# A change to a kernel

A Trainium2 kernel in raw Bass. Each change is traced through the code before it is run; then its result is given, and at the end why.

## The inputs

From the reference program:

~~~python
kernel_name = 'mk_conv_preact_d2_conv_nchw512_r4_0ec2b3'
~~~

The reference program's inputs, by name, type and shape:

~~~text
x: float32 [8, 128, 16, 16]
L0_conv_w_qkv: float32 [384, 128]
L0_conv_w_gate: float32 [4, 128]
L0_conv_b_gate: float32 [4]
L1_conv_W_qkv: float32 [128, 128]
L1_conv_b_qkv: float32 [128]
L1_conv_W_proj: float32 [128, 128]
L1_conv_b_proj: float32 [128]
~~~

## The kernel

This version passes the check below. Parts that the changes do not touch are left out, as marked.

~~~python
from contextlib import ExitStack
import concourse.bass as bass
from concourse import mybir
P = 128
B, H, W = 8, 16, 16
N = H * W
DIL = (1, 2, 4, 8)
ND = len(DIL)
CD = P // ND
HEADS = 2
HD = CD // HEADS
KK = 9
PHASES = 2
SLOTS = B // PHASES
QP = N // 4
QR = H // 4
GC = 4
H1 = 4
HD1 = P // H1
# ... lines 20 to 31 stand in the diff
AX = mybir.AxisListType
W_QKV, W_GATE, W_1, W_1T, W_PT, W_B1, W_BP, W_B1R, W_BG, W_END = 0, 384, 388, 516, 644, 772, 773, 774, 902, 906
C_ID, C_GRP, C_RED, C_BLK, C_DIL, C_END = 0, 128, 256, 384, 512, 516
def columns(d, ci):
    co = (ci - 1) * d
    return max(0, -co), min(W, W - co), co
def pieces(s):
    d = DIL[s]
    if PAD[s]:
        return [(3, 0, 1, 0, 0, 0, d, H)]
    return [(1, 1, 0, 0, 0, 0, 0, H), (2, 0, 2, d, -d, 0, d, H - d)]
def row_offsets(s, j):
# ... lines 44 to 49 stand in the diff
    ro = (ri - 1) * DIL[s]
    return max(0, -ro), min(H, H - ro)
def view(t, offset, dims):
    return bass.AP(t, offset, [[t[:].ap[0][0], P]] + [list(x) for x in dims if x[1] > 1])
def build(nc, x, wpack, consts, selc, out):
    with ExitStack() as ctx:
        def sb(name, shape):
            return ctx.enter_context(nc.sbuf_tensor(name, shape, F32))
        def sem(name):
            return ctx.enter_context(nc.semaphore(name))
        xt = sb("xt", [P, B, N])
        xn = sb("xn", [P, B, N])
        wp = sb("wp", [P, W_END])
        cs = sb("cs", [P, C_END])
        sel = sb("sel", [P, 4, ND, P])
        q = sb("q", [P, ND, PHASES, N])
        k = [sb(f"k{s}", [P, PHASES, ROWS[s], W]) for s in range(ND)]
        v = [sb(f"v{s}", [P, PHASES, ROWS[s], W]) for s in range(ND)]
        qk = [sb(f"qk{s}", [P, KK, N]) for s in range(ND)]
        pv = [sb(f"pv{s}", [P, KK, N]) for s in range(ND)]
        acc = sb("acc", [P, PHASES, ND, N])
        shifted = sb("shifted", [P, KK, QP])
        expd = sb("expd", [P, KK, QP])
        prob = sb("prob", [P, PHASES, KK, QP])
        smax = sb("smax", [P, QP])
        ssum = sb("ssum", [P, QP])
        srec = sb("srec", [P, QP])
        bst = sb("bst", [P, B, 6])
        mv = sb("mv", [P, B, 2])
        msq = sb("msq", [P, B])
        gst = sb("gst", [P, B, 2])
        gsq = sb("gsq", [P, B])
        gvar = sb("gvar", [P, B])
# ... lines 83 to 88 stand in the diff
        gsh = sb("gsh", [P, PHASES, ND])
        gex = sb("gex", [P, PHASES, ND])
        gpick = sb("gpick", [P, PHASES, ND])
        gmax = sb("gmax", [P, PHASES])
        gsum = sb("gsum", [P, PHASES])
        grec = sb("grec", [P, PHASES])
# ... lines 95 to 117 stand in the diff
        sel_zeroed = sem("sel_zeroed")
        sel_loaded = sem("sel_loaded")
        halo_zeroed = sem("halo_zeroed")
        dve_settled = sem("dve_settled")
        mhalf_set = sem("mhalf_set")
        stats_ready = sem("stats_ready")
        gstats_ready = sem("gstats_ready")
        nbias_ready = sem("nbias_ready")
# ... lines 126 to 131 stand in the diff
        gexp_ready = sem("gexp_ready")
        proj_ready = sem("proj_ready")
        proj_copied = sem("proj_copied")
        qk_ready = sem("qk_ready")
        scores_ready = sem("scores_ready")
        shift_ready = sem("shift_ready")
        exp_ready = sem("exp_ready")
        prob_ready = sem("prob_ready")
# ... lines 140 to 145 stand in the diff
        pT_ready = sem("pT_ready")
        pT_copied = sem("pT_copied")
        att_ready = sem("att_ready")
        ashift_ready = sem("ashift_ready")
        aexp_ready = sem("aexp_ready")
        ablk_ready = sem("ablk_ready")
        mT_ready = sem("mT_ready")
        mT_copied = sem("mT_copied")
        mwT_ready = sem("mwT_ready")
        mwT_copied = sem("mwT_copied")
        fin_ready = sem("fin_ready")
# ... lines 157 to 167 stand in the diff
            xv = x.rearrange("b c n -> c b n")
            for i in range(4):
                sp.dma_start(xt[:, 2 * i:2 * i + 2, :], xv[:, 2 * i:2 * i + 2, :]).then_inc(x_loaded[i], 16)
            sp.wait_ge(sel_zeroed, 1)
# ... lines 172 to 180 stand in the diff
            nc.gpsimd.memset(mhalf[:], -0.5).then_inc(mhalf_set, 1)
            nc.gpsimd.memset(sel[:], 0.0).then_inc(sel_zeroed, 1)
            for s in range(ND):
                if PAD[s]:
                    for t in (k[s], v[s]):
                        for r in (0, PAD[s] + H):
                            last = nc.gpsimd.memset(t[:, :, r:r + PAD[s], :], 0.0)
            last.then_inc(halo_zeroed, 1)
            pool.wait_ge(var_ready, 1)
# ... lines 190 to 228 stand in the diff
                    dst = (k, v)[kind - 1][s][:, :, PAD[s]:PAD[s] + H, :]
                    nc.scalar.copy(dst, src.rearrange("p (h r c) -> p h r c", h=PHASES, c=W)).then_inc(proj_copied, 1)
            act.wait_ge(gshift_ready, 1)
            nc.scalar.activation(gex[:], gsh[:], ACT.Exp).then_inc(gexp_ready, 1)
            for ph in range(PHASES):
                act.wait_ge(shift_ready, ph + 1)
# ... lines 235 to 254 stand in the diff
            def link(ins):
                settled[0] += 1
                ins.then_inc(dve_settled, 1)
                dve.wait_ge(dve_settled, settled[0])
            for s, d in enumerate(DIL):
                t = qk[s][:].rearrange("p (a i) (r c) -> p a (i r) c", i=3, c=W)
                nc.vector.memset(t[:, 0, :, 0:d], 0.0)
                last = nc.vector.memset(t[:, 2, :, W - d:W], 0.0)
            link(last)
            for s, d in enumerate(DIL):
                if not PAD[s]:
                    t = qk[s][:].rearrange("p (a i) n -> p a i n", i=3)
# ... lines 267 to 285 stand in the diff
                link(nc.vector.tensor_tensor(gsq[:, bs], gst[:, bs, 0], gst[:, bs, 0], ALU.mult))
                nc.vector.scalar_tensor_tensor(out=gvar[:, bs], in0=gst[:, bs, 1], scalar=EPS, in1=gsq[:, bs],
                                               op0=ALU.add, op1=ALU.subtract).then_inc(var_ready, 1)
            def norm_bias(bs, g):
# ... lines 290 to 302 stand in the diff
                dst = pexp[:, ph, :].rearrange("p (i j h) -> p i j h", j=SLOTS, h=HEADS)
                nc.vector.tensor_copy(dst, view(pooled, ph, [[0, P // (SLOTS * HEADS)], [PHASES, SLOTS], [0, HEADS]])
                                      ).then_inc(pexp_ready, 1)
            def gate_shift():
                dve.wait_ge(glog_ready, 1)
                bg = wp[:, W_BG:W_BG + ND]
                link(nc.vector.tensor_tensor(glog[:], ps[:, ST, 32:32 + PHASES * ND].rearrange("p (h s) -> p h s", s=ND),
                                             view(wp, W_BG, [[0, PHASES], [1, ND]]), ALU.add))
                link(nc.vector.tensor_reduce(gmax[:], glog[:], AX.X, ALU.max))
                nc.vector.tensor_tensor(gsh[:], glog[:], view(gmax, 0, [[1, PHASES], [0, ND]]),
                                        ALU.subtract).then_inc(gshift_ready, 1)
            def gate_pick():
                dve.wait_ge(gexp_ready, 1)
                link(nc.vector.tensor_reduce(gsum[:], gex[:], AX.X, ALU.add))
                link(nc.vector.reciprocal(grec[:], gsum[:]))
# ... lines 318 to 337 stand in the diff
                if ph:
                    dve.wait_ge(exp_ready, ph)
                nc.vector.tensor_tensor(shifted[:], view(ps, 512 * SC, [[QP, KK], [1, QP]]),
                                        view(smax, 0, [[0, KK], [1, QP]]), ALU.subtract).then_inc(shift_ready, 1)
            def softmax_divide(ph):
                dve.wait_ge(exp_ready, ph + 1)
                link(nc.vector.tensor_reduce(ssum[:], view(expd, 0, [[1, QP], [QP, KK]]), AX.X, ALU.add))
                link(nc.vector.reciprocal(srec[:], ssum[:]))
                nc.vector.scalar_tensor_tensor(out=prob[:, ph, :, :], in0=expd[:], scalar=gate[:, ph:ph + 1],
                                               in1=view(srec, 0, [[0, KK], [1, QP]]), op0=ALU.mult, op1=ALU.mult
                                               ).then_inc(prob_ready, 1)
            def multiply_pv(ph, s, part):
                ci = CENTRE_FIRST[part]
                c = 12 * ph + 3 * s + part
                if c == 0:
                    dve.wait_ge(proj_copied, len(tiles))
                dve.wait_ge(spread_ready, c + 1)
                if ph and part == 0:
                    dve.wait_ge(added, ADDS * (s + 1))
                c0, c1, co = columns(DIL[s], ci)
                nc_ = c1 - c0
                for n, ri, dri, r0, dr, a0, da, rows in pieces(s):
                    o = view(pv[s], (3 * ci + ri) * N + r0 * W + c0, [[dri * N + dr * W, n], [W, rows], [1, nc_]])
                    if ci == 1 and n == 1:
                        o = view(acc, (ph * ND + s) * N, [[W, rows], [1, nc_]])
                    a = view(ps, 1024 * (c % 2) + 64 * r0 + W * ri + c0, [[W * dri + 64 * dr, n], [64, rows], [1, nc_]])
# ... lines 364 to 439 stand in the diff
                return nc.tensor.matmul(o, w, m, start=start, stop=stop)
# ... lines 441 to 468 stand in the diff
                    for j in range(4):
                        last = mm(ps[32 * j:32 * j + 32, bank, 0:(b - a) * QP].rearrange("p (o n) -> p o n", n=QP), w,
                                  qk[s][:, a:b, QP * j:QP * j + QP], start=(s == 0), stop=(s == ND - 1))
                last.then_inc(scores_ready, 1)
# ... lines 473 to 478 stand in the diff
                        pe.wait_ge(pv_ready, c - 1)
                    c0, c1, _ = columns(DIL[s], ci)
                    for j in range(4):
                        i0, i1 = row_offsets(s, j)
                        dims = lambda slot, row: [[slot, i1 - i0], [row, QR], [1, c1 - c0]]
                        o = view(ps, 1024 * (c % 2) + 64 * QR * j + W * i0 + c0, dims(W, 64))
# ... lines 485 to 560 stand in the diff
    from concourse.bass_utils import run_bass_kernel_spmd
    def get(name):
        return np.asarray(inputs[name])
    w1, b1 = get("L1_conv_W_qkv"), get("L1_conv_b_qkv")
    wpack = np.concatenate([
        get("L0_conv_w_qkv").T, get("L0_conv_w_gate").T, w1, w1.T, get("L1_conv_W_proj").T, b1[:, None],
        get("L1_conv_b_proj")[:, None], np.broadcast_to(b1, (P, P)), np.broadcast_to(get("L0_conv_b_gate"), (P, ND))],
        axis=1)
    p = np.arange(P)
    score = np.arange(32)
    head_of = 2 * (p // CD) + p % CD // HD
    reduce_ = np.zeros((P, ND, 32), np.float32)
    for s in range(ND):
        reduce_[p, s, 8 * s + head_of] = 1
    consts = np.concatenate([
        np.eye(P, dtype=np.float32), (p[:, None] // GC == p // GC).astype(np.float32) / GC, reduce_.reshape(P, -1),
        (p[:, None] // HD1 == p // HD1).astype(np.float32),
        (p[:, None] % 32 // 8 == np.arange(ND)).astype(np.float32)], axis=1)
    selc = np.zeros((32, ND, P), np.float32)
    for s in range(ND):
        selc[:, s, :] = score[:, None] == 8 * s + head_of
    arrays = {"x_dram": np.ascontiguousarray(get("x").reshape(B, P, N)),
# ... lines 583 to 585 left out
    args = [nc.dram_tensor(n, a.shape, mybir.dt.from_np(a.dtype), kind="ExternalInput").ap() for n, a in arrays.items()]
    out = nc.dram_tensor("out_dram", (B, P, N), F32, kind="ExternalOutput").ap()
    build(nc, *args, out)
    r = run_bass_kernel_spmd(nc, [arrays], core_ids=[0])
    return r.results[0]["out_dram"].reshape(B, P, H, W)
~~~

## The check

Each version is built for the chip and then run in the instruction-level simulator with its race detector on. The run must end, and the outputs must be finite and agree with the reference within bounds. A version can fail by a data race, a semaphore race, a deadlock, NaN or inf, wrong values, a read of memory that it has not written, or a refusal by the build. The simulator fills memory that was never written with NaN and refuses most reads of bytes that still belong to an earlier tile.

## Change 1, to the kernel above

~~~diff
--- before.py
+++ after.py
@@ -20,12 +20,21 @@
 PAD = [d if d < 4 else 0 for d in DIL]
 ROWS = [H + 2 * p for p in PAD]
 EPS = 1e-5
-ADDS = KK - 1
-CENTRE_FIRST = (1, 0, 2)
-SECOND_AFTER = (1, 2, 3, 5, 7, 8, 10)
-SECOND_PE = ((0, 1), (2, 3), (4,), (5, 6))
 SCALE0 = float(HD) ** -0.5
 SCALE1 = float(N) ** -0.5
+CENTRE_FIRST = (1, 0, 2)
+GB = 2
+GROUPS = B // GB
+NORM_ON_ACT = (1, 3, 5)
+DVE_BETWEEN = {8: ((0, 0),), 9: ((0, 1),), 10: ((1, 0),), 11: ((1, 1), (2, 0))}
+PE_BETWEEN = {2: ((0, 0), (0, 1)), 3: ((1, 0), (1, 1))}
+RSQRT_AFTER = ((1, 4), (1, 7))
+PE_CHAIN, DVE_CHAIN, ACT_CHAIN = (0, 2, 7, 9, 13, 15, 17), (1, 3, 5, 8, 10, 12, 18), (6, 11, 14, 16)
+START = (0, 2, 5, 8)
+def order(chain, between=()):
+    every = [(step, g) for step in range(len(chain)) for g in range(GROUPS)]
+    taken = [x for xs in dict(between).values() for x in xs]
+    return sorted((x for x in every if x not in taken), key=lambda x: (chain[x[0]] + START[x[1]], x[1]))
 F32 = mybir.dt.float32
 ALU = mybir.AluOpType
 ACT = mybir.ActivationFunctionType
@@ -44,6 +53,14 @@
     if PAD[s]:
         return 0, 3
     return (0 if QR * j >= DIL[s] else 1), (3 if QR * j + DIL[s] < H else 2)
+def additions(s):
+    pairs = [(3 * ci + 1, 3 * ci + ri) for ci, ri in ((1, 0), (0, 0), (1, 2), (0, 2), (2, 0))]
+    pairs += [(4, 1), (7, 8), (4, 7)]
+    after = [None, None, 0, 1, None, 3, 4, 6]
+    return [(t, a, f) for (t, a), f in zip(pairs, after)]
+ADDS = len(additions(0))
+ADD_NEEDS = (1, 2, 2, 2, 3, 3, 3, 3)
+POOL_SUMS = (ND, 2)
 def valid_rows(s, ri):
     if PAD[s]:
         return 0, H
@@ -83,6 +100,7 @@
         mhalf = sb("mhalf", [P, B])
         rstd = sb("rstd", [P, B])
         nbias = sb("nbias", [P, B])
+        warm = sb("warm", [P, 1])
         pooled = sb("pooled", [P, B])
         pexp = sb("pexp", [P, PHASES, P])
         glog = sb("glog", [P, PHASES, ND])
@@ -95,23 +113,23 @@
         gsel = sb("gsel", [P, PHASES])
         gate = sb("gate", [P, PHASES])
         x1 = sb("x1", [P, B, N])
-        xn1 = sb("xn1", [P, SLOTS, N])
-        pT = sb("pT", [P, SLOTS, 2, P])
-        amax = sb("amax", [P, SLOTS])
-        ash = sb("ash", [P, SLOTS, HD1])
-        aex = sb("aex", [P, SLOTS, HD1])
-        asum = sb("asum", [P, SLOTS])
-        arec = sb("arec", [P, SLOTS])
-        anorm = sb("anorm", [P, SLOTS, HD1])
-        ablk = sb("ablk", [P, SLOTS, P])
-        mT = sb("mT", [P, SLOTS, P])
-        mwT = sb("mwT", [P, SLOTS, P])
-        obias = sb("obias", [P, SLOTS])
-        ot = sb("ot", [P, B, N])
+        xn1 = sb("xn1", [P, GROUPS, GB, N])
+        pT = sb("pT", [P, GROUPS, GB * 2, P])
+        amax = sb("amax", [P, GROUPS, GB])
+        ash = sb("ash", [P, GROUPS, GB, HD1])
+        aex = sb("aex", [P, GROUPS, GB, HD1])
+        asum = sb("asum", [P, GROUPS, GB])
+        arec = sb("arec", [P, GROUPS, GB])
+        anorm = sb("anorm", [P, GROUPS, GB, HD1])
+        ablk = sb("ablk", [P, GROUPS, GB, P])
+        mT = sb("mT", [P, GROUPS, GB, P])
+        mwT = sb("mwT", [P, GROUPS, GB, P])
+        obias = sb("obias", [P, GROUPS, GB])
         ps = ctx.enter_context(nc.psum_tensor("ps", [P, 8, 512], F32))
         SC = 4
         ST = 7
-        LP, LS = 4, 6
+        PROJ_BANKS = (0, 1, 2, 3, 6)
+        FIRST_BANK, SECOND_BANK = (4, 6, 0, 2), (5, 7, 1, 3)
         x_loaded = [sem(f"x_loaded{i}") for i in range(4)]
         w_loaded = sem("w_loaded")
         c_loaded = sem("c_loaded")
@@ -126,6 +144,7 @@
         var_ready = sem("var_ready")
         rstd_ready = sem("rstd_ready")
         xn_ready = sem("xn_ready")
+        xn_act_ready = sem("xn_act_ready")
         pexp_ready = sem("pexp_ready")
         glog_ready = sem("glog_ready")
         gshift_ready = sem("gshift_ready")
@@ -140,6 +159,7 @@
         spread_ready = sem("spread_ready")
         pv_ready = sem("pv_ready")
         added = sem("added")
+        dve_added = sem("dve_added")
         restored = sem("restored")
         obias_ready = sem("obias_ready")
         xn1_ready = sem("xn1_ready")
@@ -157,11 +177,21 @@
         out_ready = sem("out_ready")
         out_stored = sem("out_stored")
         ident = cs[:, C_ID:C_ID + P]
-        xph = xt[:].rearrange("p (j h) n -> p h j n", h=PHASES)
-        x1ph = x1[:].rearrange("p (j h) n -> p h j n", h=PHASES)
-        mvph = mv[:].rearrange("p (j h) t -> p h j t", h=PHASES)
+        def group(g):
+            first = PHASES * GB * (g % 2) + g // 2
+            return slice(first, first + PHASES * (GB - 1) + 1, PHASES)
+        def batch(g, i):
+            return group(g).start + PHASES * i
         tiles = [(kind, s) for s in range(ND) for kind in (0, 1)] + [(2, s) for s in range(ND)]
-        PROJ_BANKS = 6
+        def operands(ph, s, n, target, slot):
+            ci, ri = divmod(slot, 3)
+            c0, c1, _ = columns(DIL[s], ci)
+            r0, r1 = valid_rows(s, ri)
+            def rect(t):
+                return t.rearrange("p (r c) -> p r c", c=W)[:, r0:r1, c0:c1]
+            o = rect(acc[:, ph, s, :] if target == 4 else pv[s][:, target, :])
+            a = rect(pv[s][:, 4, :]) if n == 0 and PAD[s] else o
+            return o, a, rect(pv[s][:, slot, :])
         block = ctx.enter_context(nc.Block())
         @block.sync
         def _(sp):
@@ -172,9 +202,9 @@
             for j in range(4):
                 sp.dma_start(sel[32 * j:32 * j + 32, j, :, :], selc).then_inc(sel_loaded, 16)
             for n in range(B):
-                b = PHASES * (n % SLOTS) + n // SLOTS
+                b = batch(n // GB, n % GB)
                 sp.wait_ge(out_ready, n + 1)
-                sp.dma_start(out[b], ot[:, b, :]).then_inc(out_stored, 16)
+                sp.dma_start(out[b], x1[:, b, :]).then_inc(out_stored, 16)
             sp.wait_ge(out_stored, 16 * B)
         @block.gpsimd
         def _(pool):
@@ -190,39 +220,39 @@
             pool.wait_ge(mhalf_set, 1)
             nc.gpsimd.tensor_tensor(rstd[:], gvar[:], mhalf[:], ALU.pow).then_inc(rstd_ready, 1)
             def rsqrt(g):
-                bs = slice(g - 1, B, PHASES)
-                pool.wait_ge(var_ready, g + 1)
-                nc.gpsimd.tensor_tensor(rstd[:, bs], gvar[:, bs], mhalf[:, bs], ALU.pow).then_inc(rstd_ready, 1)
-            def add(s, ph, n, slot, first=None):
-                ci, ri = divmod(slot, 3)
-                c0, c1, _ = columns(DIL[s], ci)
-                r0, r1 = valid_rows(s, ri)
-                def rect(t):
-                    return t.rearrange("p (r c) -> p r c", c=W)[:, r0:r1, c0:c1]
-                total = rect(acc[:, ph, s, :])
-                if n:
-                    pool.wait_ge(added, ADDS * (ND * ph + s) + n)
-                src = total if first is None else rect(pv[s][:, first, :])
-                nc.gpsimd.tensor_tensor(total, src, rect(pv[s][:, slot, :]), ALU.add).then_inc(added, 1)
+                pool.wait_ge(var_ready, g + 2)
+                nc.gpsimd.tensor_tensor(rstd[:, group(g)], gvar[:, group(g)], mhalf[:, group(g)],
+                                        ALU.pow).then_inc(rstd_ready, 1)
+            base = 0
             for ph in range(PHASES):
-                for s in range(ND):
-                    if ph == 1 and s == 1:
-                        rsqrt(1)
-                    n = 0
-                    for part, ci in enumerate(CENTRE_FIRST):
-                        pool.wait_ge(pv_ready, 12 * ph + 3 * s + part + 1)
-                        for slot in (3 * ci, 3 * ci + 2) if ci == 1 else (3 * ci, 3 * ci + 1, 3 * ci + 2):
-                            add(s, ph, n, slot, first=4 if n == 0 and PAD[s] else None)
-                            n += 1
-            rsqrt(2)
+                for s in range(POOL_SUMS[ph]):
+                    for n, (target, slot, after) in enumerate(additions(s)):
+                        chunk = 12 * ph + 3 * s + ADD_NEEDS[n]
+                        if n == 0 or ADD_NEEDS[n] > ADD_NEEDS[n - 1]:
+                            pool.wait_ge(pv_ready, chunk)
+                        if after is not None:
+                            pool.wait_ge(added, base + after + 1)
+                        o, a, b = operands(ph, s, n, target, slot)
+                        nc.gpsimd.tensor_tensor(o, a, b, ALU.add).then_inc(added, 1)
+                        if ph == 1 and (s, n) in RSQRT_AFTER:
+                            rsqrt(RSQRT_AFTER.index((s, n)))
+                    base += ADDS
+            for g in range(len(RSQRT_AFTER), GROUPS):
+                rsqrt(g)
         @block.scalar
         def _(act):
             act.dma_start(wp[:], wpack).then_inc(w_loaded, 16)
             act.dma_start(cs[:], consts).then_inc(c_loaded, 16)
+            act.wait_ge(mhalf_set, 1)
+            nc.scalar.activation(warm[:], mhalf[:, 0:1], ACT.Exp)
+            act.wait_ge(nbias_ready, 1)
+            for b in NORM_ON_ACT:
+                nc.scalar.activation(xn[:, b, :], xt[:, b, :], ACT.Identity, bias=nbias[:, b:b + 1],
+                                     scale=rstd[:, b:b + 1]).then_inc(xn_act_ready, 1)
             act.wait_ge(halo_zeroed, 1)
             for n, (kind, s) in enumerate(tiles):
                 act.wait_ge(proj_ready, n + 1)
-                src = ps[:, n % PROJ_BANKS, :]
+                src = ps[:, PROJ_BANKS[n % len(PROJ_BANKS)], :]
                 if kind == 0:
                     nc.scalar.copy(q[:, s, :, :], src.rearrange("p (h n) -> p h n", h=PHASES)).then_inc(proj_copied, 1)
                 else:
@@ -235,20 +265,26 @@
                 if ph:
                     act.wait_ge(prob_ready, ph)
                 nc.scalar.activation(expd[:], shifted[:], ACT.Exp, scale=SCALE0).then_inc(exp_ready, 1)
-            for ph in range(PHASES):
-                act.wait_ge(nbias_ready, ph + 2)
-                if ph:
-                    act.wait_ge(fin_ready, SLOTS * ph)
-                for j in range(SLOTS):
-                    b = PHASES * j + ph
-                    nc.scalar.activation(xn1[:, j, :], x1[:, b, :], ACT.Identity, bias=nbias[:, b:b + 1],
+            def norm(g):
+                act.wait_ge(nbias_ready, g + 2)
+                for i in range(GB):
+                    b = batch(g, i)
+                    nc.scalar.activation(xn1[:, g, i, :], x1[:, b, :], ACT.Identity, bias=nbias[:, b:b + 1],
                                          scale=rstd[:, b:b + 1]).then_inc(xn1_ready, 1)
-                act.wait_ge(ashift_ready, ph + 1)
-                nc.scalar.activation(aex[:], ash[:], ACT.Exp, scale=SCALE1).then_inc(aexp_ready, 1)
-                act.wait_ge(mT_ready, ph + 1)
-                nc.scalar.copy(mT[:], ps[:, LS + 1, :].rearrange("p (j n) -> p j n", j=SLOTS)).then_inc(mT_copied, 1)
-                act.wait_ge(mwT_ready, ph + 1)
-                nc.scalar.copy(mwT[:], ps[:, LP, :].rearrange("p (j n) -> p j n", j=SLOTS)).then_inc(mwT_copied, 1)
+            def attention_exp(g):
+                act.wait_ge(ashift_ready, g + 1)
+                nc.scalar.activation(aex[:, g], ash[:, g], ACT.Exp, scale=SCALE1).then_inc(aexp_ready, 1)
+            def copy_fused(g):
+                act.wait_ge(mT_ready, g + 1)
+                nc.scalar.copy(mT[:, g], ps[:, FIRST_BANK[g], 0:GB * P].rearrange("p (i n) -> p i n", i=GB)
+                               ).then_inc(mT_copied, 1)
+            def copy_fused_projection(g):
+                act.wait_ge(mwT_ready, g + 1)
+                nc.scalar.copy(mwT[:, g], ps[:, SECOND_BANK[g], 0:GB * P].rearrange("p (i n) -> p i n", i=GB)
+                               ).then_inc(mwT_copied, 1)
+            steps = (norm, attention_exp, copy_fused, copy_fused_projection)
+            for step, g in order(ACT_CHAIN):
+                steps[step](g)
         @block.vector
         def _(dve):
             settled = [0]
@@ -267,19 +303,17 @@
                     nc.vector.memset(t[:, :, 0, 0:d * W], 0.0)
                     last = nc.vector.memset(t[:, :, 2, (H - d) * W:N], 0.0)
             link(last)
-            def channel_stats(src, b0s, g):
-                for b in b0s:
-                    if g == 0 and b % 2 == 0:
+            def channel_stats(src, bs):
+                for b in range(B)[bs]:
+                    if src is xt and b % 2 == 0:
                         dve.wait_ge(x_loaded[b // 2], 16)
                     last = nc.vector.bn_stats(bst[:, b, :], src[:, b, :])
                 link(last)
-                for b in b0s:
+                for b in range(B)[bs]:
                     last = nc.vector.bn_aggr(mv[:, b, :], bst[:, b, :])
                 link(last)
-                bs = slice(b0s[0], B, b0s[1] - b0s[0])
                 link(nc.vector.tensor_tensor(msq[:, bs], mv[:, bs, 0], mv[:, bs, 0], ALU.mult))
                 nc.vector.tensor_tensor(mv[:, bs, 1], mv[:, bs, 1], msq[:, bs], ALU.add).then_inc(stats_ready, 1)
-                return bs
             def group_variance(bs, n, bank, g):
                 dve.wait_ge(gstats_ready, g + 1)
                 link(nc.vector.tensor_copy(gst[:, bs, :], ps[:, bank, 0:2 * n].rearrange("p (b t) -> p b t", t=2)))
@@ -290,13 +324,15 @@
                 dve.wait_ge(rstd_ready, g + 1)
                 nc.vector.scalar_tensor_tensor(out=nbias[:, bs], in0=gst[:, bs, 0], scalar=-1.0, in1=rstd[:, bs],
                                                op0=ALU.mult, op1=ALU.mult).then_inc(nbias_ready, 1)
-            every = channel_stats(xt, range(B), 0)
+            every = slice(0, B)
+            channel_stats(xt, every)
             group_variance(every, B, ST, 0)
             norm_bias(every, 0)
             dve.wait_ge(nbias_ready, 1)
             for b in range(B):
-                nc.vector.tensor_scalar(xn[:, b, :], xt[:, b, :], rstd[:, b:b + 1], nbias[:, b:b + 1],
-                                        ALU.mult, ALU.add).then_inc(xn_ready, 1)
+                if b not in NORM_ON_ACT:
+                    nc.vector.tensor_scalar(xn[:, b, :], xt[:, b, :], rstd[:, b:b + 1], nbias[:, b:b + 1],
+                                            ALU.mult, ALU.add).then_inc(xn_ready, 1)
             link(nc.vector.tensor_tensor(pooled[:], mv[:, :, 0], rstd[:], ALU.mult))
             link(nc.vector.tensor_tensor(pooled[:], pooled[:], nbias[:], ALU.add))
             for ph in range(PHASES):
@@ -318,20 +354,19 @@
                 link(nc.vector.tensor_tensor(gpick[:], gex[:], view(cs, C_DIL, [[0, PHASES], [1, ND]]), ALU.mult))
                 link(nc.vector.tensor_reduce(gsel[:], gpick[:], AX.X, ALU.add))
                 link(nc.vector.tensor_tensor(gate[:], gsel[:], grec[:], ALU.mult))
-            def multiply_qk(ph, s):
+            def multiply_qk(ph, s, ci):
                 if ph == 0:
                     dve.wait_ge(proj_copied, 2 * s + 2)
-                else:
+                elif ci == 0:
                     dve.wait_ge(scores_ready, s + 1)
-                for ci in range(3):
-                    c0, c1, co = columns(DIL[s], ci)
-                    nc_ = c1 - c0
-                    for n, ri, dri, r0, dr, a0, da, rows in pieces(s):
-                        o = view(qk[s], (3 * ci + ri) * N + r0 * W + c0, [[dri * N + dr * W, n], [W, rows], [1, nc_]])
-                        a = view(q, (s * PHASES + ph) * N + r0 * W + c0, [[dr * W, n], [W, rows], [1, nc_]])
-                        b = view(k[s], (ph * ROWS[s] + a0) * W + c0 + co, [[da * W, n], [W, rows], [1, nc_]])
-                        last = nc.vector.tensor_tensor(o, a, b, ALU.mult)
-                last.then_inc(qk_ready, 1)
+                c0, c1, co = columns(DIL[s], ci)
+                for n, ri, dri, r0, dr, a0, da, rows in pieces(s):
+                    o = view(qk[s], (3 * ci + ri) * N + r0 * W + c0, [[dri * N + dr * W, n], [W, rows], [1, c1 - c0]])
+                    a = view(q, (s * PHASES + ph) * N + r0 * W + c0, [[dr * W, n], [W, rows], [1, c1 - c0]])
+                    b = view(k[s], (ph * ROWS[s] + a0) * W + c0 + co, [[da * W, n], [W, rows], [1, c1 - c0]])
+                    last = nc.vector.tensor_tensor(o, a, b, ALU.mult)
+                if ci == 2:
+                    last.then_inc(qk_ready, 1)
             def softmax_shift(ph):
                 dve.wait_ge(scores_ready, ND * (ph + 1))
                 link(nc.vector.tensor_reduce(smax[:], view(ps, 512 * SC, [[1, QP], [QP, KK]]), AX.X, ALU.max))
@@ -364,76 +399,83 @@
                     b = view(v[s], (ph * ROWS[s] + a0) * W + c0 + co, [[da * W, n], [W, rows], [1, nc_]])
                     last = nc.vector.tensor_tensor(o, a, b, ALU.mult)
                 last.then_inc(pv_ready, 1)
-            batches = [range(ph, B, PHASES) for ph in range(PHASES)]
-            def first_residual(ph):
-                dve.wait_ge(restored, ph + 1)
-                for half in range(2):
-                    last = nc.vector.tensor_tensor(x1ph[:, ph, 2 * half:2 * half + 2, :],
-                                                   xph[:, ph, 2 * half:2 * half + 2, :],
-                                                   ps[:, LS + half, :].rearrange("p (j n) -> p j n", j=2), ALU.add)
-                link(last)
-                channel_stats(x1, batches[ph], ph + 1)
-            def copy_pT(ph):
-                for half in range(2):
-                    dve.wait_ge(pT_ready, SLOTS * ph + 2 * half + 2)
-                    nc.vector.tensor_tensor(pT[:, 2 * half:2 * half + 2, :, :].rearrange("p j t n -> p (j t) n"),
-                                            ps[:, LP + half, :].rearrange("p (a n) -> p a n", n=P),
-                                            view(wp, W_B1R, [[0, 4], [1, P]]), ALU.add).then_inc(pT_copied, 1)
-            def attention_shift(ph):
-                dve.wait_ge(att_ready, ph + 1)
-                att = ps[:, LS, 0:SLOTS * HD1].rearrange("p (j e) -> p j e", e=HD1)
-                link(nc.vector.tensor_reduce(amax[:], att, AX.X, ALU.max))
-                nc.vector.tensor_tensor(ash[:], att, view(amax, 0, [[1, SLOTS], [0, HD1]]),
+            def add_neighbours(ph, s):
+                done = ADDS * (s - POOL_SUMS[ph])
+                for n, (target, slot, after) in enumerate(additions(s)):
+                    if n == 0 or ADD_NEEDS[n] > ADD_NEEDS[n - 1]:
+                        dve.wait_ge(pv_ready, 12 * ph + 3 * s + ADD_NEEDS[n])
+                    if after is not None:
+                        dve.wait_ge(dve_added, done + after + 1)
+                    o, a, b = operands(ph, s, n, target, slot)
+                    nc.vector.tensor_tensor(o, a, b, ALU.add).then_inc(dve_added, 1)
+            def first_residual(g):
+                dve.wait_ge(restored, g + 1)
+                link(nc.vector.tensor_tensor(x1[:, group(g), :], xt[:, group(g), :],
+                                             ps[:, FIRST_BANK[g], :].rearrange("p (i n) -> p i n", i=GB), ALU.add))
+                channel_stats(x1, group(g))
+            def second_variance(g):
+                group_variance(group(g), GB, SECOND_BANK[g], g + 1)
+            def second_norm_bias(g):
+                norm_bias(group(g), g + 1)
+            def copy_pT(g):
+                dve.wait_ge(pT_ready, g + 1)
+                nc.vector.tensor_tensor(pT[:, g], ps[:, FIRST_BANK[g], :].rearrange("p (a n) -> p a n", n=P),
+                                        view(wp, W_B1R, [[0, 2 * GB], [1, P]]), ALU.add).then_inc(pT_copied, 1)
+            def attention_shift(g):
+                dve.wait_ge(att_ready, g + 1)
+                att = ps[:, SECOND_BANK[g], 0:GB * HD1].rearrange("p (i e) -> p i e", e=HD1)
+                link(nc.vector.tensor_reduce(amax[:, g], att, AX.X, ALU.max))
+                nc.vector.tensor_tensor(ash[:, g], att, view(amax, GB * g, [[1, GB], [0, HD1]]),
                                         ALU.subtract).then_inc(ashift_ready, 1)
-            def attention_divide(ph):
-                dve.wait_ge(aexp_ready, ph + 1)
-                link(nc.vector.tensor_reduce(asum[:], aex[:], AX.X, ALU.add))
-                link(nc.vector.reciprocal(arec[:], asum[:]))
-                link(nc.vector.tensor_tensor(anorm[:], aex[:], view(arec, 0, [[1, SLOTS], [0, HD1]]), ALU.mult))
-                nc.vector.tensor_tensor(ablk[:].rearrange("p j (h e) -> p j h e", h=H1),
-                                        view(anorm, 0, [[HD1, SLOTS], [0, H1], [1, HD1]]),
-                                        view(cs, C_BLK, [[0, SLOTS], [HD1, H1], [1, HD1]]),
+            def attention_divide(g):
+                dve.wait_ge(aexp_ready, g + 1)
+                link(nc.vector.tensor_reduce(asum[:, g], aex[:, g], AX.X, ALU.add))
+                link(nc.vector.reciprocal(arec[:, g], asum[:, g]))
+                link(nc.vector.tensor_tensor(anorm[:, g], aex[:, g], view(arec, GB * g, [[1, GB], [0, HD1]]), ALU.mult))
+                nc.vector.tensor_tensor(ablk[:, g].rearrange("p i (h e) -> p i h e", h=H1),
+                                        view(anorm, GB * HD1 * g, [[HD1, GB], [0, H1], [1, HD1]]),
+                                        view(cs, C_BLK, [[0, GB], [HD1, H1], [1, HD1]]),
                                         ALU.mult).then_inc(ablk_ready, 1)
-            def output_bias(ph):
-                dve.wait_ge(mwT_ready, ph + 1)
-                nc.vector.tensor_scalar(obias[:], ps[:, LP + 1, 0:SLOTS], wp[:, W_BP:W_BP + 1], None,
-                                        ALU.add).then_inc(obias_ready, 1)
-                dve.wait_ge(obias_ready, ph + 1)
-            def second_residual(ph):
-                for j in range(SLOTS):
-                    b = PHASES * j + ph
-                    dve.wait_ge(fin_ready, SLOTS * ph + (j // 2) * 2 + 2)
-                    nc.vector.scalar_tensor_tensor(out=ot[:, b, :], in0=ps[:, LS + j // 2, N * (j % 2):N * (j % 2) + N],
-                                                   scalar=obias[:, j:j + 1], in1=x1[:, b, :], op0=ALU.add,
+            def second_residual(g):
+                dve.wait_ge(mwT_ready, g + 1)
+                link(nc.vector.tensor_scalar(obias[:, g], ps[:, FIRST_BANK[g], GB * P:GB * P + GB],
+                                             wp[:, W_BP:W_BP + 1], None, ALU.add))
+                dve.wait_ge(fin_ready, g + 1)
+                for i in range(GB):
+                    b = batch(g, i)
+                    nc.vector.scalar_tensor_tensor(out=x1[:, b, :], in0=ps[:, SECOND_BANK[g], N * i:N * i + N],
+                                                   scalar=obias[:, g, i:i + 1], in1=x1[:, b, :], op0=ALU.add,
                                                    op1=ALU.add).then_inc(out_ready, 1)
-            def second_block(ph):
-                bs = slice(ph, B, PHASES)
-                return [lambda: first_residual(ph), lambda: group_variance(bs, SLOTS, LP, ph + 1),
-                        lambda: norm_bias(bs, ph + 1), lambda: copy_pT(ph), lambda: attention_shift(ph),
-                        lambda: attention_divide(ph), lambda: output_bias(ph), lambda: second_residual(ph)]
+            steps = (first_residual, second_variance, second_norm_bias, copy_pT, attention_shift, attention_divide,
+                     second_residual)
             for s in range(ND):
-                multiply_qk(0, s)
+                for ci in range(3):
+                    multiply_qk(0, s, ci)
             gate_shift()
-            multiply_qk(1, 0)
+            for ci in range(3):
+                multiply_qk(1, 0, ci)
             gate_pick()
             softmax_shift(0)
-            multiply_qk(1, 1)
+            multiply_qk(1, 1, 0)
             softmax_divide(0)
-            for s in range(ND):
-                for part in range(3):
-                    multiply_pv(0, s, part)
-                if s + 2 < ND:
-                    multiply_qk(1, s + 2)
-                if s == 2:
+            multiply_qk(1, 1, 1)
+            multiply_qk(1, 1, 2)
+            for c in range(12):
+                multiply_pv(0, c // 3, c % 3)
+                if c < 6:
+                    multiply_qk(1, 2 + c // 3, c % 3)
+                if c == 7:
                     softmax_shift(1)
-            softmax_divide(1)
-            second = second_block(0)
+                if c == 9:
+                    softmax_divide(1)
             for c in range(12):
                 multiply_pv(1, c // 3, c % 3)
-                if c in SECOND_AFTER:
-                    second.pop(0)()
-            for step in second + second_block(1):
-                step()
+                if c % 3 == 2 and c // 3 >= POOL_SUMS[1]:
+                    add_neighbours(1, c // 3)
+                for step, g in DVE_BETWEEN.get(c, ()):
+                    steps[step](g)
+            for step, g in order(DVE_CHAIN, DVE_BETWEEN):
+                steps[step](g)
         @block.tensor
         def _(pe):
             def mm(o, w, m, start=True, stop=True):
@@ -441,28 +483,30 @@
             pe.wait_ge(c_loaded, 16)
             pe.wait_ge(stats_ready, 1)
             mm(ps[:, ST, 0:2 * B], cs[:, C_GRP:C_GRP + P], mv[:].rearrange("p b t -> p (b t)")).then_inc(gstats_ready, 1)
-            pe.wait_ge(w_loaded, 16)
-            pe.wait_ge(xn_ready, B)
-            for n, (kind, s) in enumerate(tiles):
-                if n >= PROJ_BANKS:
-                    pe.wait_ge(proj_copied, n - PROJ_BANKS + 1)
+            def project(n):
+                kind, s = tiles[n]
+                bank = PROJ_BANKS[n % len(PROJ_BANKS)]
+                if n >= len(PROJ_BANKS):
+                    pe.wait_ge(proj_copied, n - len(PROJ_BANKS) + 1)
                 w0 = W_QKV + P * kind + CD * s
                 for j in range(SLOTS):
-                    last = mm(ps[32 * j:32 * j + 32, n % PROJ_BANKS, :], wp[:, w0:w0 + CD],
+                    if n == 0:
+                        done = [b for b in range(2 * j + 2) if b in NORM_ON_ACT]
+                        if done:
+                            pe.wait_ge(xn_act_ready, len(done))
+                        pe.wait_ge(xn_ready, 2 * j + 2 - len(done))
+                    last = mm(ps[32 * j:32 * j + 32, bank, :], wp[:, w0:w0 + CD],
                               xn[:, 2 * j:2 * j + 2, :].rearrange("p h n -> p (h n)"))
                 last.then_inc(proj_ready, 1)
-                if n == 7:
-                    pe.wait_ge(pexp_ready, PHASES)
-                    pe.wait_ge(var_ready, 1)
-                    for ph in range(PHASES):
-                        last = mm(ps[:, ST, 32 + ND * ph:32 + ND * ph + ND], pexp[:, ph, :], wp[:, W_GATE:W_GATE + ND])
-                    last.then_inc(glog_ready, 1)
+            def gate_logits():
+                pe.wait_ge(pexp_ready, PHASES)
+                pe.wait_ge(var_ready, 1)
+                for ph in range(PHASES):
+                    last = mm(ps[:, ST, 32 + ND * ph:32 + ND * ph + ND], pexp[:, ph, :], wp[:, W_GATE:W_GATE + ND])
+                last.then_inc(glog_ready, 1)
             def sum_scores(ph, s):
-                if s == 0:
-                    if ph:
-                        pe.wait_ge(shift_ready, ph)
-                    else:
-                        pe.wait_ge(proj_copied, len(tiles))
+                if s == 0 and ph:
+                    pe.wait_ge(shift_ready, ph)
                 pe.wait_ge(qk_ready, ND * ph + s + 1)
                 w = cs[:, C_RED + 32 * s:C_RED + 32 * s + 32]
                 for a, b, bank in ((0, 8, SC), (8, 9, SC + 1)):
@@ -473,6 +517,7 @@
             def spread(ph, s):
                 if s == 0:
                     pe.wait_ge(prob_ready, ph + 1)
+                    pe.wait_ge(proj_copied, len(tiles))
                 for part, ci in enumerate(CENTRE_FIRST):
                     c = 12 * ph + 3 * s + part
                     if c >= 2:
@@ -485,76 +530,82 @@
                         m = view(prob, (ph * KK + 3 * ci + i0) * QP + c0, dims(QP, W))
                         last = mm(o, sel[:, j, s, :], m)
                     last.then_inc(spread_ready, 1)
-            def restore(ph):
-                pe.wait_ge(added, ADDS * ND * (ph + 1))
-                if ph:
-                    pe.wait_ge(out_ready, SLOTS * ph)
-                for j in range(SLOTS):
+            def restore(g):
+                ph, first = g // 2, GB * (g % 2)
+                if g % 2 == 0:
+                    pe.wait_ge(added, ADDS * sum(POOL_SUMS[:ph + 1]))
+                    if POOL_SUMS[ph] < ND:
+                        pe.wait_ge(dve_added, ADDS * (ND - POOL_SUMS[ph]))
+                if g == 0:
+                    pe.wait_ge(shift_ready, PHASES)
+                if g == 2:
+                    pe.wait_ge(pv_ready, 12 * PHASES)
+                for i in range(GB):
                     for s in range(ND):
-                        last = mm(ps[32 * s:32 * s + 32, LS + j // 2, N * (j % 2):N * (j % 2) + N],
-                                  ident[:, 32 * j:32 * j + 32], acc[:, ph, s, :])
+                        last = mm(ps[32 * s:32 * s + 32, FIRST_BANK[g], N * i:N * i + N],
+                                  ident[:, 32 * (first + i):32 * (first + i) + 32], acc[:, ph, s, :])
                 last.then_inc(restored, 1)
-            def group_stats(ph):
-                pe.wait_ge(stats_ready, ph + 2)
-                if ph:
-                    pe.wait_ge(mwT_copied, ph)
-                else:
-                    pe.wait_ge(shift_ready, PHASES)
-                mm(ps[:, LP, 0:2 * SLOTS].rearrange("p (j t) -> p j t", t=2), cs[:, C_GRP:C_GRP + P],
-                   mvph[:, ph, :, :]).then_inc(gstats_ready, 1)
-            def project_tokens(ph):
-                pe.wait_ge(var_ready, ph + 2)
-                if ph:
-                    pe.wait_ge(obias_ready, ph)
-                for j in range(SLOTS):
-                    pe.wait_ge(xn1_ready, SLOTS * ph + j + 1)
+            def group_stats(g):
+                pe.wait_ge(stats_ready, g + 2)
+                if g == 1:
+                    pe.wait_ge(gexp_ready, 1)
+                mm(ps[:, SECOND_BANK[g], 0:2 * GB].rearrange("p (i t) -> p i t", t=2), cs[:, C_GRP:C_GRP + P],
+                   mv[:, group(g), :]).then_inc(gstats_ready, 1)
+            def project_tokens(g):
+                for i in range(GB):
+                    pe.wait_ge(xn1_ready, GB * g + i + 1)
                     for t in range(2):
-                        last = mm(ps[:, LP + j // 2, 256 * (j % 2) + P * t:256 * (j % 2) + P * t + P],
-                                  xn1[:, j, P * t:P * t + P], wp[:, W_1T:W_1T + P])
-                    last.then_inc(pT_ready, 1)
-            def attention(ph):
-                for j in range(SLOTS):
-                    if j % 2 == 0:
-                        pe.wait_ge(pT_copied, 2 * ph + j // 2 + 1)
+                        last = mm(ps[:, FIRST_BANK[g], N * i + P * t:N * i + P * t + P],
+                                  xn1[:, g, i, P * t:P * t + P], wp[:, W_1T:W_1T + P])
+                last.then_inc(pT_ready, 1)
+            def attention(g):
+                pe.wait_ge(pT_copied, g + 1)
+                for i in range(GB):
                     for t in range(2):
                         for h in range(H1):
-                            last = mm(ps[32 * h:32 * h + 32, LS, HD1 * j:HD1 * j + HD1], pT[:, j, t, HD1 * h:HD1 * h + HD1],
-                                      pT[:, j, t, HD1 * h:HD1 * h + HD1], start=(t == 0), stop=(t == 1))
+                            w = pT[:, g, 2 * i + t, HD1 * h:HD1 * h + HD1]
+                            last = mm(ps[32 * h:32 * h + 32, SECOND_BANK[g], HD1 * i:HD1 * i + HD1], w, w,
+                                      start=(t == 0), stop=(t == 1))
                 last.then_inc(att_ready, 1)
-            def fuse(ph):
-                pe.wait_ge(ablk_ready, ph + 1)
-                for j in range(SLOTS):
-                    last = mm(ps[:, LS + 1, P * j:P * j + P], ablk[:, j, :], wp[:, W_PT:W_PT + P])
+            def fuse(g):
+                pe.wait_ge(ablk_ready, g + 1)
+                for i in range(GB):
+                    last = mm(ps[:, FIRST_BANK[g], P * i:P * i + P], ablk[:, g, i, :], wp[:, W_PT:W_PT + P])
                 last.then_inc(mT_ready, 1)
-            def fuse_projection(ph):
-                pe.wait_ge(mT_copied, ph + 1)
-                for j in range(SLOTS):
-                    mm(ps[:, LP, P * j:P * j + P], wp[:, W_1:W_1 + P], mT[:, j, :])
-                for j in range(SLOTS):
-                    last = mm(ps[:, LP + 1, j:j + 1], mT[:, j, :], wp[:, W_B1:W_B1 + 1])
+            def fuse_projection(g):
+                pe.wait_ge(mT_copied, g + 1)
+                for i in range(GB):
+                    mm(ps[:, SECOND_BANK[g], P * i:P * i + P], wp[:, W_1:W_1 + P], mT[:, g, i, :])
+                for i in range(GB):
+                    last = mm(ps[:, FIRST_BANK[g], GB * P + i:GB * P + i + 1], mT[:, g, i, :], wp[:, W_B1:W_B1 + 1])
                 last.then_inc(mwT_ready, 1)
-            def finish(ph):
-                pe.wait_ge(mwT_copied, ph + 1)
-                for j in range(SLOTS):
-                    mm(ps[:, LS + j // 2, N * (j % 2):N * (j % 2) + N], mwT[:, j, :], xn1[:, j, :]).then_inc(fin_ready, 1)
-            second = [restore, group_stats, project_tokens, attention, fuse, fuse_projection, finish]
+            def finish(g):
+                pe.wait_ge(mwT_copied, g + 1)
+                for i in range(GB):
+                    last = mm(ps[:, SECOND_BANK[g], N * i:N * i + N], mwT[:, g, i, :], xn1[:, g, i, :])
+                last.then_inc(fin_ready, 1)
+            steps = (restore, group_stats, project_tokens, attention, fuse, fuse_projection, finish)
+            for n in range(8):
+                project(n)
+            gate_logits()
             for s in range(ND):
                 sum_scores(0, s)
+                project(8 + s)
+            sum_scores(1, 0)
             pe.wait_ge(sel_loaded, 64)
-            sum_scores(1, 0)
+            spread(0, 0)
             sum_scores(1, 1)
-            spread(0, 0)
             spread(0, 1)
             sum_scores(1, 2)
+            sum_scores(1, 3)
             spread(0, 2)
-            sum_scores(1, 3)
             spread(0, 3)
             for s in range(ND):
                 spread(1, s)
-                for step in SECOND_PE[s]:
-                    second[step](0)
-            for step in second:
-                step(1)
+                for step, g in PE_BETWEEN.get(s, ()):
+                    steps[step](g)
+            for step, g in order(PE_CHAIN, PE_BETWEEN):
+                steps[step](g)
 def kernel(**inputs):
     import numpy as np
     import concourse.bacc as bacc
~~~

### Trace

1. Diff in order.
- Constants: `ADDS` becomes 8 via `additions`; groups `GB`, `GROUPS`; chains and `order`.
- Buffers: `warm` new; `xn1`, `pT`, `ablk`, `mT`, `mwT` and others gain a group dim; `ot` goes.
- Banks: `PROJ_BANKS = (0, 1, 2, 3, 6)`, `FIRST_BANK (4,6,0,2)`, `SECOND_BANK (5,7,1,3)`.
- Semaphores: `xn_act_ready` and `dve_added` are added; `obias_ready` falls idle.
- Sync: stores from `x1`. Pool: sums as pairs, `rsqrt` per group. ACT: warm-up Exp, three `xn` slices, chain of four steps.
- DVE: `xn` split, `multiply_qk` per column, `add_neighbours`, chain of seven steps.
- PE: `project(n)`, `gate_logits`, grouped second block; the lines `pe.wait_ge(w_loaded, 16)` and `pe.wait_ge(xn_ready, B)` go.

2. Do the additions sum all nine slots? The pairs are n0 (4,3), n1 (1,0), n2 (4,5), n3 (1,2), n4 (7,6), n5 (4,1), n6 (7,8), n7 (4,7): eight, so ADDS=8. n2 waits base+1, n3 base+2, n5 base+4 (n2 and n3 both done), n6 base+5, n7 base+7. Rectangles follow the slot, so (4,1) covers all rows and the ci=0 columns, which slot 1 holds. On a PAD dilation n0 reads pv slot 4 into `acc`; otherwise the centre is already in `acc`. ADD_NEEDS is 1 for n0 (ci=1), 2 from n1 (ci=0) and 3 from n4 (ci=2), agreeing with CENTRE_FIRST. Pool reuse of pv in phase 1 is held by `dve.wait_ge(added, ADDS * (s + 1))`, 8 to 32, all from phase 0.

3. DVE sums for s=2,3: `done` is 0 then 8. n0 waits pv_ready 12+6+1=19, n4 waits 21; these are increments DVE has already issued. restore(2) waits added 48 and dve_added 16, which cover six Pool sums and two DVE sums. The counts agree.

4. Groups: `group(0)` is 0,2; `group(1)` 4,6; `group(2)` 1,3; `group(3)` 5,7. restore uses `ident` columns 32*(first+i), with first 0 or 2, so j=0..3 is covered in both phases. Store order batch(n//2, n%2) equals the order of second_residual by g, since its key is 18+START. `out_ready` n+1 therefore names the batch stored.

5. Does any bank get overwritten early? Projection n=8..11 uses banks 3,6,0,1 and waits proj_copied 4..7, the previous users' counts. Scores use 4 and 5, no longer projection banks. spread(0,0) waits proj_copied 12 before touching banks 0 to 3. restore(0) into bank 4 waits shift_ready 2; group_stats(1) into bank 7 waits gexp_ready 1, after DVE read the gate logits; restore(2) waits pv_ready 24. Inside a group, project_tokens waits xn1 (after the residual read), attention waits pT_copied, fuse waits ablk, fuse_projection waits mT_copied, finish waits mwT_copied. While ACT reads SECOND for mwT, DVE reads FIRST for `obias`. No two engines meet in one bank.

6. Deadlock? In phase 1, DVE at c=8 runs first_residual(0), needing restore(0), which PE issues after spread(1,2); that spread needs pv_ready only up to 19. At c=9, pv needs spread_ready 22; PE's chunk 21 needs pv_ready 20. second_variance(0) at c=10 needs group_stats(0), after spread(1,3), whose last wait is pv_ready 22, met by c=9. Pool's rsqrt(0) after (1,4) waits var_ready 2, which DVE gives at c=10 with no wait on later Pool work. Then restore(2), key 5, heads PE's tail and first_residual(2), key 6, DVE's. Later keys put each producer before its consumer, g=3 ending with PE 25 before DVE 26. No cycle appears.

7. `xn` split: project(0) waits (xn_act, xn_ready) of (1,1), (2,2), (3,3), (3,5). DVE writes 0,2,4,6,7 in order, so batch 4 is there at count 3, and the last count is 5. ACT reads `xt`, `rstd` and `nbias` behind nbias_ready 1, which follows all x loads. `warm` reads `mhalf` behind mhalf_set. Operands are legal.

8. Space: xn1, pT, ablk, mT and mwT grow by about 14 KiB and `ot` frees 8 KiB. The total is near 186 KiB against about 208 KiB usable.

9. Removed waits. `obias_ready` waits are replaced by `link` and per-group buffers. `pe.wait_ge(xn_ready, B)` is replaced in project(0). What replaces `pe.wait_ge(w_loaded, 16)`? The DMA is `act.dma_start(wp[:], wpack).then_inc(w_loaded, 16)`. project(0) reads `wp[:, w0:w0 + CD]`, w0=0, as the stationary operand. Before it PE waits `c_loaded` 16, stats_ready 1, xn_act_ready and xn_ready. None of these follows from w_loaded: stats come from x, nbias from stats. The PE hunk prints the whole run from `mm` through project, and no engine's printed lines wait on `w_loaded` any more. ACT and DVE give no transitive edge either.

10. Could `c_loaded` stand in, as `cs` is issued after `wp` on the same ACT queue? The Trainium skill, page "DMA: Bandwidth & Descriptors", says completion is not FIFO per issuing engine, and that the ordering an author has is the DMA's own completion semaphore. It also says an engine's semaphore write lands after that engine's earlier writes. Both transfers span 128 partitions, so with k=16 on the same engines, silicon would probably have `wp` landed. In simulated time, too, `wp` likely lands long before the statistics finish, so values may well come out right. But a race detector following semaphores sees a DMA write of `wp` and a matmul read with no edge between them. Later readers (gate_logits, `W_1T`, `W_B1R`, `W_BG`) inherit the gap.

11. Weighing: sums, banks, groups and progress close. The one fault is the unordered read of `wp` in project(0), present on every schedule, so the forecast is a data race. The remaining doubt is whether the detector credits queue order through `c_loaded`; in that case the version would pass.

Verdict before the run: it fails with a data race (chance of passing: 13 in 100).

### Result

The version passed the check.

## Why change 1 passed

A near version deadlocked:

~~~text
DeadlockException: Deadlock detected!
simulate(): machine quiescent with 66 timeline(s) still parked — deadlock:
  core 0 I-1009: parked on SemWait { wait: SyncWait { sync_type: semaphore, id: 135, ant_name: Some("xn1_ready"), wait_mode: sem_ge_imm, wait_value: Some(3), wait_reg: None }, receive_overhead_ns: 29 }
  core 0 I-194: parked on SemWait { wait: SyncWait { sync_type: semaphore, id: 114, ant_name: Some("var_ready"), wait_mode: sem_ge_imm, wait_value: Some(4), wait_reg: None }, receive_overhead_ns: 35 }
[cut]
~~~

From that version to this one (the hunks that bear on the fault; one other is left out):

~~~diff
--- before.py
+++ after.py
@@ -27,14 +27,13 @@
 GROUPS = B // GB
 NORM_ON_ACT = (1, 3, 5)
-def pipelined(steps, first_skip=0):
-    skip = first_skip or [0] * GROUPS
-    order = [(t - g, g) for t in range(steps + GROUPS - 1) for g in range(GROUPS) if 0 <= t - g < steps]
-    return [(s, g) for s, g in order if s >= skip[g]]
 DVE_BETWEEN = {8: ((0, 0),), 9: ((0, 1),), 10: ((1, 0),), 11: ((1, 1), (2, 0))}
-DVE_SECOND = pipelined(7, [3, 2, 0, 0])
 PE_BETWEEN = {2: ((0, 0), (0, 1)), 3: ((1, 0), (1, 1))}
-PE_SECOND = pipelined(7, [2, 2, 0, 0])
-ACT_SECOND = pipelined(4)
 RSQRT_AFTER = ((1, 4), (1, 7))
+PE_CHAIN, DVE_CHAIN, ACT_CHAIN = (0, 2, 7, 9, 13, 15, 17), (1, 3, 5, 8, 10, 12, 18), (6, 11, 14, 16)
+START = (0, 2, 5, 8)
+def order(chain, between=()):
+    every = [(step, g) for step in range(len(chain)) for g in range(GROUPS)]
+    taken = [x for xs in dict(between).values() for x in xs]
+    return sorted((x for x in every if x not in taken), key=lambda x: (chain[x[0]] + START[x[1]], x[1]))
 F32 = mybir.dt.float32
 ALU = mybir.AluOpType
@@ -285,5 +284,5 @@
                                ).then_inc(mwT_copied, 1)
             steps = (norm, attention_exp, copy_fused, copy_fused_projection)
-            for step, g in ACT_SECOND:
+            for step, g in order(ACT_CHAIN):
                 steps[step](g)
         @block.vector
@@ -476,5 +475,5 @@
                 for step, g in DVE_BETWEEN.get(c, ()):
                     steps[step](g)
-            for step, g in DVE_SECOND:
+            for step, g in order(DVE_CHAIN, DVE_BETWEEN):
                 steps[step](g)
         @block.tensor
@@ -606,5 +605,5 @@
                 for step, g in PE_BETWEEN.get(s, ()):
                     steps[step](g)
-            for step, g in PE_SECOND:
+            for step, g in order(PE_CHAIN, PE_BETWEEN):
                 steps[step](g)
 def kernel(**inputs):
~~~

The easiest break was the interleaving of four groups over the in-order PE, ACT and DVE queues. The near version shows it.

There PE reached `project_tokens(1)`, parked on `xn1_ready` 3, ahead of `group_stats(2)`. ACT had `attention_exp(0)` before `norm(1)`. DVE had `second_variance(2)` before `attention_shift(0)`. PE therefore needed `norm(1)`, which stood behind an exp that needed DVE's shift; DVE waited for `gstats_ready` 4, which stood behind PE's wait. Pool's `var_ready` 4 is the wait of `rsqrt(2)`, starved by the same `second_variance(2)`.

Here `key=lambda x: (chain[x[0]] + START[x[1]], x[1])` gives PE, ACT and DVE one clock: `group_stats(2)` 7, `norm(1)` and `second_variance(2)` 8, `project_tokens(1)` 9, `attention_shift(0)` 10, `attention_exp(0)` 11. Each wait points to a smaller key, which is the deciding rule, and it comes from the code.

The read of `wp` has no wait on `w_loaded`; `pe.wait_ge(c_loaded, 16)` likely covers it. `wp` precedes `cs` on ACT's queue and both span 128 partitions. By the Trainium skill's DMA page that means k = 16 on the same engines, and each engine's semaphore write lands after its earlier writes.

On a chip. No chip run of this version is shown, and a pass in the simulator leaves that open.

The trace in hindsight. Steps 9 to 11 went wrong. Step 9 is right that no printed wait on `w_loaded` remains, but its "None of these follows from w_loaded" passes over `c_loaded`, whose DMA is queued behind that of `wp`. Step 10 then quoted the strongly ordered semaphore write and the equal 16 engines, yet gave the read no edge, and step 11 called it an unordered read present on every schedule. It assumed that the detector sees no edge without the DMA's own semaphore. "Not FIFO per issuing engine" is illustrated on the page by a later k = 1 DMA after a k = 16 one; `wp` and `cs` both have 128 partitions outermost, so a full `c_loaded` implies that `wp` landed. The page still advises waiting on the first DMA's own semaphore. That the checker credits this order is likely, inferred from the pass.

Step 6 reached the right verdict on progress, but "Later keys put each producer before its consumer" was checked only at its ends. The keys of `group_stats(2)`, `norm(1)` and `attention_shift(0)` were the ones to compare. The counts in steps 2 to 5, 7 and 8 hold.

To carry over. When work on several groups is interleaved over in-order engine queues, compare every wait's producer and consumer positions across all queues. When a DMA's wait is dropped, check whether a later DMA on that queue, using the same 16 engines, is waited for in full.
